# A change to a kernel

A Trainium2 kernel in raw Bass. Each change is traced through the code before it is run; then its result is given, and at the end why.

## The inputs

The reference program's inputs, by name, type and shape:

~~~text
x: float32 [16, 64, 256]
ctx_768: float32 [16, 1024, 192]
L0_xattn_Wq: float32 [256, 256]
L0_xattn_bq: float32 [256]
L0_xattn_Wk: float32 [256, 192]
L0_xattn_bk: float32 [256]
L0_xattn_Wv: float32 [256, 192]
L0_xattn_bv: float32 [256]
L0_attn_w_qkv: float32 [256, 768]
L0_attn_ln_w: float32 [256]
L0_attn_w_proj: float32 [256, 256]
L0_ffn_gate_w: float32 [8, 256]
L0_ffn_w1: float32 [8, 256, 704]
L0_ffn_w2: float32 [8, 704, 256]
L0_ffn_w3: float32 [8, 256, 704]
L0_ffn_sw1: float32 [256, 384]
L0_ffn_sw2: float32 [384, 256]
L0_ffn_sw3: float32 [256, 384]
L1_xattn_Wq: float32 [256, 256]
L1_xattn_bq: float32 [256]
L1_xattn_Wkv: float32 [512, 192]
L1_xattn_bkv: float32 [512]
L1_xattn_Wo: float32 [256, 256]
L1_xattn_bo: float32 [256]
L1_attn_attention_mask: int32 [4, 512]
L1_attn_ln_attn_g: float32 [256]
L1_attn_ln_attn_b: float32 [256]
L1_attn_Wq: float32 [256, 256]
L1_attn_bq: float32 [256]
L1_attn_Wk: float32 [256, 256]
L1_attn_bk: float32 [256]
L1_attn_Wv: float32 [256, 256]
L1_attn_bv: float32 [256]
L1_attn_ln_conv_g: float32 [256]
L1_attn_ln_conv_b: float32 [256]
L1_attn_conv_w: float32 [256, 64, 4]
L1_attn_conv_b: float32 [256]
L1_attn_ln_boom_g: float32 [256]
L1_attn_ln_boom_b: float32 [256]
L1_attn_Wb: float32 [1024, 256]
L1_attn_bb: float32 [1024]
L1_attn_Wu: float32 [256, 1024]
L1_attn_bu: float32 [256]
L1_ffn_router_W: float32 [256, 8]
L1_ffn_router_b: float32 [8]
L1_ffn_W1: float32 [8, 256, 1024]
L1_ffn_b1: float32 [8, 1024]
L1_ffn_W2: float32 [8, 1024, 256]
L1_ffn_b2: float32 [8, 256]
L2_xattn_Wq: float32 [256, 512]
L2_xattn_Wk: float32 [192, 512]
L2_xattn_Wv: float32 [192, 512]
L2_xattn_Wo: float32 [512, 256]
L2_xattn_bo: float32 [256]
L2_attn_theta_log: float32 [128]
L2_attn_nu_log: float32 [128]
L2_attn_gamma_log: float32 [128]
L2_attn_B_re: float32 [128, 256]
L2_attn_B_im: float32 [128, 256]
L2_attn_C_re: float32 [256, 128]
L2_attn_C_im: float32 [256, 128]
L2_attn_D: float32 [256]
L2_ffn_Wg: float32 [256, 8]
L2_ffn_bg: float32 [8]
L2_ffn_W1: float32 [8, 256, 1024]
L2_ffn_W2: float32 [8, 256, 1024]
L2_ffn_W3: float32 [8, 1024, 256]
L3_xattn_Wq: float32 [256, 512]
L3_xattn_Wk: float32 [192, 512]
L3_xattn_Wv: float32 [192, 512]
L3_xattn_Wo: float32 [512, 256]
L3_xattn_bo: float32 [256]
L3_attn_in_proj_w: float32 [256, 1024]
L3_attn_conv_w: float32 [512, 1, 3]
L3_attn_conv_b: float32 [512]
L3_attn_x_proj_w: float32 [512, 544]
L3_attn_dt_proj_w: float32 [512, 512]
L3_attn_dt_proj_b: float32 [512]
L3_attn_out_proj_w: float32 [512, 256]
L3_attn_A_log: float32 [512, 16]
L3_attn_D_param: float32 [512]
L3_ffn_k0: bool [512, 1024]
L3_ffn_k1: bool [1024, 1024]
L3_ffn_k2: bool [1024, 256]
L3_ffn_s0: float32 []
L3_ffn_s1: float32 []
L3_ffn_s2: float32 []
~~~

## The kernel

This version passes the check below. Parts that the changes do not touch are left out, as marked.

~~~python
import concourse.bass as bass
from concourse import mybir
from contextlib import ExitStack
F32 = mybir.dt.float32
F32R = mybir.dt.float32r
U8 = mybir.dt.uint8
I32 = mybir.dt.int32
ALU = mybir.AluOpType
ACT = mybir.ActivationFunctionType
AX = mybir.AxisListType
P = 128
B, S, D = 16, 64, 256
T = B * S
NT = T // P
DC = D // P
SK, CC = 1024, 192
C1 = CC - P
KT = SK // P
HALF = 512
HT = NT // 2
EPS = 1e-5
LANDINGS = ((0, 1), (2, 3), (4, 5), (6,), (7,))
LANDING = [n for n, tiles in enumerate(LANDINGS) for _ in tiles]
class Chip:
    SEMS = 36
    def __init__(self, nc):
        self.nc = nc
        self.sets = [[nc.alloc_semaphore(f"stage_{s}_{n}") for n in range(self.SEMS)] for s in range(2)]
# ... lines 29 to 34 stand in the diff
        self.gathered_early = [nc.alloc_semaphore(f"early_rows_gathered_{n}") for n in range(2)]
        self.moved = self.routed = 0
        self.up_bias_in = [nc.alloc_semaphore(f"up_bias_in_{n}") for n in range(2)]
        self.slots_cleared = nc.alloc_semaphore("slots_cleared")
        self.slots_scattered = nc.alloc_semaphore("slots_scattered")
        self.slots_gathered = [nc.alloc_semaphore(f"slots_gathered_{n}") for n in range(len(LANDINGS))]
        self.slots_gathered_early = [nc.alloc_semaphore(f"early_slots_gathered_{n}") for n in range(2)]
        self.far = nc.alloc_semaphore("weights_of_later_stages")
        self.far_loads = 0
        self.keys_in = [nc.alloc_semaphore(f"keys_in_{n}") for n in range(4)]
        self.context_in = [nc.alloc_semaphore(f"context_in_{n}") for n in range(4)]
        self.lam_ready, self.angle_ready = nc.alloc_semaphore("lambda_ready"), nc.alloc_semaphore("angle_ready")
        self.phase_steps = nc.alloc_semaphore("phase_steps")
        self.first_keys_in, self.first_context_in = nc.alloc_semaphore("first_keys_in"), nc.alloc_semaphore("first_context_in")
        self.first_keys = self.first_contexts = 0
        self.step_filled, self.step_copied = nc.alloc_semaphore("step_weights_filled"), nc.alloc_semaphore("step_weights_copied")
        self.step_kept = nc.alloc_semaphore("step_weights_kept")
        self.first_up_in = [nc.alloc_semaphore(f"first_experts_up_{n}") for n in range(2)]
        self.first_down_in = [nc.alloc_semaphore(f"first_experts_down_{n}") for n in range(2)]
    def load_far(self, sync, loads):
        for to, source in loads:
# ... lines 56 to 60 left out
class Stage:
    def __init__(self, chip):
        self.chip, self.nc = chip, chip.nc
        self.mine = list(chip.sets[chip.stages % 2])
        self.other = chip.sets[(chip.stages + 1) % 2]
# ... lines 66 to 73 left out
    def sbuf(self, *shape, dtype=F32):
        self.chip.names = n = self.chip.names + 1
        return self.stack.enter_context(self.nc.sbuf_tensor(f"buf{n}", list(shape), dtype))
    def psum(self, *shape):
        self.chip.names = n = self.chip.names + 1
        return self.stack.enter_context(self.nc.psum_tensor(f"acc{n}", list(shape), F32))
# ... lines 80 to 91 left out
    def __init__(self, eng, sem, base=0):
        self.eng, self.sem, self.base, self.n = eng, sem, base, 0
# ... lines 94 to 97 left out
class Statistics:
    def __init__(self, chip, st, src, twice=False, ahead=False):
        self.src, self.twice, self.n, self.ahead = src, twice, chip.norm, ahead
        self.measured, self.rooted = st.sems(2)
        self.raw = st.sbuf(P, NT, 6)
    def tile(self, dve, j):
        n = self.n
        if self.ahead and j == NT - 1:
            return
        dve.bn_stats(self.raw[:, j, :], self.src[:, j, :]).then_inc(self.measured, 1)
        dve.wait_ge(self.measured, 2 * j + 1)
        dve.bn_aggr(n.mv[:, j, :], self.raw[:, j, :]).then_inc(self.measured, 1)
    def close(self, dve):
# ... lines 111 to 115 left out
        if self.twice:
# ... lines 117 to 120 left out
        if self.twice:
# ... lines 122 to 126 left out
    def root(self, act):
# ... lines 128 to 134 left out
        if self.twice:
            act.wait_ge(self.measured, 2 * NT + 3)
            act.activation(n.std[:, :], n.var[:, :], ACT.Sqrt, bias=n.eps[:, 0:1]).then_inc(self.rooted, 1)
class Ahead:
    def __init__(self, chip, st, statistics, keep, tiles):
        self.chip, self.statistics, self.keep, self.tiles = chip, statistics, keep, tiles
        self.links = 0
        self.rooted, self.inverted, self.normed, self.turned = st.sems(4)
        chip.normed_tiles = tiles
# ... lines 144 to 175 left out
    def copy(self, act, acc, dst, gain=None):
        act.wait_ge(self.turned, 1)
        for c in range(DC):
            if gain is None:
                act.copy(dst[:, c, halves(0)], acc(c))
            else:
                act.activation(dst[:, c, halves(0)], acc(c), ACT.Identity, bias=gain[:, 1, c:c + 1], scale=gain[:, 0, c:c + 1])
class FirstHalf:
    def __init__(self, chip, st, statistics, keep, dst, banks):
        self.chip, self.statistics, self.keep, self.dst, self.banks = chip, statistics, keep, dst, banks
        self.scaled, self.by_act, self.by_dve, self.turned = st.sems(4)
        chip.normed_tiles = HT
# ... lines 188 to 194 left out
    def on_vector(self, dve, measure):
# ... lines 196 to 204 left out
        dve.tensor_copy(self.dst[:, 1, halves(0)], self.banks[1])
    def on_scalar(self, act):
# ... lines 207 to 222 left out
        act.copy(self.dst[:, 0, halves(0)], self.banks[0])
    def on_tensor(self, pe):
        for j, sem, value in ((0, self.by_act, 1), (1, self.by_act, 2), (2, self.by_dve, 1), (3, self.by_act, 3)):
            pe.wait_ge(sem, value)
            for c in range(DC):
                ins = pe.transpose(self.banks[c][:, tile(j)], self.keep[:, j, tile(c)], self.chip.ident[:, :])
# ... lines 229 to 231 left out
        self.chip, self.landed = chip, landed
    def one_tile(self, dve, c, X, j):
        chip, n = self.chip, self.chip.norm
# ... lines 235 to 262 left out
class StepWeights:
# ... lines 264 to 268 left out
    def products(self, pe, banks, units):
        C = 4
        for n in units:
            a, r = n // C, n % C
            ins = pe.matmul(banks[a][:, :], self.x_part[:, r, tile(a)], self.dt[:, r, :], start=(r == 0), stop=(r == C - 1))
            if r == C - 1:
                ins.then_inc(self.filled, 1)
    def keep(self, act, banks, out, dram, a):
        act.wait_ge(self.filled, a + 1)
        act.copy(out[:, a, :], banks[a][:, :]).then_inc(self.copied, 1)
# ... lines 279 to 304 left out
def normed_jobs(chip, src, keep, dst, ident, jobs, loads=(), gain=None, twice=False, sets=(), setup=None, early=None,
                at=None, then=None, nbanks=4, also=None, stats=None, own=None, each_half=None, rest_at=None, ahead=None, both=False):
    nc = chip.nc
    n = chip.norm
    first, chip.normed_tiles = chip.normed_tiles, 0
    late, chip.late = chip.late, None
    rstd, shift = (n.rstd2, n.shift2) if twice else (n.rstd, n.shift)
# ... lines 312 to 316 left out
    with Stage(chip) as st:
        turned = [[None if late and h == 0 else st.psum(P, HALF) for h in range(2)] for c in range(DC)]
        banks = [st.psum(P, HALF) for _ in range(nbanks)]
        (cleared, dve_normed, act_normed, features_turned, dve_copied, act_copied, prepared, filled, act_done, dve_done,
         steps, act_steps, last_measured, last_rooted) = st.sems(14)
        done = {"act": act_done, "dve": dve_done, "steps": steps, "act_steps": act_steps}
        early, then, at = early or {}, then or {}, at or {}
        statistics = Statistics(chip, st, stats, ahead=ahead is not None) if stats is not None else None
        next_norm = Ahead(chip, st, statistics, ahead, NT - 1) if ahead is not None else None
        features = Features(first, both, dve_copied, act_copied)
# ... lines 327 to 335 left out
        def turn_rest(pe):
            if first:
                turn_tiles(pe, range(HT, NT))
                if sets:
                    pe.wait_ge(cleared, len(sets))
        features.turn_rest = turn_rest
        work = own(st, turned, banks, features, act_steps, statistics, next_norm) if own is not None else {}
        turn, counts = [], {"act": 0, "dve": 0}
        for _, _, _, on, _ in jobs:
            counts[on] += 1
            turn.append(counts[on])
        if rest_at is None:
            rest_at = next((i for i, job in enumerate(jobs) if job[0]), len(jobs))
# ... lines 349 to 354 left out
        def copy_by_act(act, c, h):
            if gain is None:
                return act.copy(to(c, h), source(c, h))
            return act.activation(to(c, h), source(c, h), ACT.Identity, bias=gain[:, 1, c:c + 1], scale=gain[:, 0, c:c + 1])
# ... lines 359 to 372 left out
        def _(dve):
# ... lines 374 to 387 left out
            for buffer, value in sets:
# ... lines 389 to 394 left out
            for h in range(0 if first else 2):
                dve.wait_ge(features_turned, 4 * h + 4)
                if gain is None:
                    dve.tensor_copy(to(1, h), source(1, h)).then_inc(dve_copied, 1)
                else:
                    dve.tensor_scalar(to(1, h), source(1, h), gain[:, 0, 1:2], gain[:, 1, 1:2], ALU.mult, ALU.add
# ... lines 401 to 405 left out
            for i, (half, pairs, (r, w), on, write) in enumerate(jobs):
                if i in at.get("dve", {}):
                    at["dve"][i](dve, done)
                if on == "dve":
                    dve.wait_ge(filled, i + 1)
                    write(dve, banks[i % nbanks][rows(r), 0:w]).then_inc(dve_done, 1)
# ... lines 412 to 418 left out
        def _(act):
# ... lines 420 to 441 left out
            for i, (half, pairs, (r, w), on, write) in enumerate(jobs):
                if first and not late and i == rest_at:
# ... lines 444 to 446 left out
                if on == "act":
                    act.wait_ge(filled, i + 1)
                    write(act, banks[i % nbanks][rows(r), 0:w]).then_inc(act_done, 1)
            if "act" in then:
                then["act"](act, done)
            if next_norm:
                next_norm.wait_normed(act)
# ... lines 454 to 456 left out
        def _(pe):
            if not first:
                idle_products(chip, pe, banks[nbanks - 1], 1)
                turn_tiles(pe, range(NT))
                if sets:
                    pe.wait_ge(cleared, len(sets))
# ... lines 463 to 465 left out
            for i, (half, pairs, (r, w), on, write) in enumerate(jobs):
                if i == rest_at:
                    turn_rest(pe)
                if half + 1 > halves_in:
                    halves_in = half + 1
                    features.wait(pe, half)
# ... lines 472 to 474 left out
                for k, (lhsT, rhs) in enumerate(pairs):
                    ins = pe.matmul(banks[i % nbanks][rows(r), 0:w], lhsT, rhs, start=(k == 0),
# ... lines 477 to 482 left out
        if "pool" in work or next_norm:
            @block.gpsimd
            def _(pool):
                if "pool" in work:
                    work["pool"](pool)
                if next_norm:
                    next_norm.scale(pool)
def matmul_jobs(chip, jobs, loads, setup=None, nbanks=6, then=None, stats=None, twice=False, ahead=(), also=None, first=None,
                between=None):
    nc = chip.nc
    with Stage(chip) as st:
        banks = [st.psum(P, HALF) for _ in range(nbanks)]
        loaded, prepared, filled, act_done, dve_done, steps, act_steps, pool_steps = st.sems(8)
        done = {"act": act_done, "dve": dve_done, "steps": steps, "act_steps": act_steps, "pool_steps": pool_steps}
        then = then or {}
        turn, counts = [], {"act": 0, "dve": 0}
        for _, _, on, _ in jobs:
            counts[on] += 1
            turn.append(counts[on])
        statistics = Statistics(chip, st, stats, twice=twice) if stats is not None else None
# ... lines 503 to 514 left out
        def _(pe):
# ... lines 516 to 519 left out
            for n, (pairs, (r, w), on, write) in enumerate(jobs):
# ... lines 521 to 523 left out
                for k, (lhsT, rhs) in enumerate(pairs):
                    ins = pe.matmul(banks[n % nbanks][rows(r), 0:w], lhsT, rhs, start=(k == 0),
# ... lines 526 to 530 left out
        def _(act):
# ... lines 532 to 537 left out
            for n, (pairs, (r, w), on, write) in enumerate(jobs):
                if on == "act":
                    act.wait_ge(filled, n + 1)
                    write(act, banks[n % nbanks][rows(r), 0:w]).then_inc(act_done, 1)
# ... lines 542 to 546 left out
        def _(dve):
# ... lines 548 to 554 left out
            for n, (pairs, (r, w), on, write) in enumerate(jobs):
                if on == "dve":
                    dve.wait_ge(filled, n + 1)
                    write(dve, banks[n % nbanks][rows(r), 0:w]).then_inc(dve_done, 1)
# ... lines 559 to 573 left out
def copy_out(dst):
    def write(eng, acc):
        return eng.copy(dst, acc) if is_scalar_engine(eng) else eng.tensor_copy(dst, acc)
    return write
# ... lines 578 to 584 left out
class Phases:
    def __init__(self, chip, sb, w):
        self.chip = chip
# ... lines 588 to 591 left out
        self.loads = [(self.par[:, n:n + 1], w["L2_attn_" + x]) for n, x in enumerate(("theta_log", "nu_log", "gamma_log"))
                      ] + [(self.restart[:, :], w["L2_attn_restart"].partition_broadcast(P))]
# ... lines 594 to 596 left out
        chip, par = self.chip, self.par
# ... lines 598 to 642 left out
def lru(chip, X, xn, xnT, ident, w, front, ahead):
# ... lines 644 to 646 left out
    with ExitStack() as es:
        sb = buffers(chip, es)
# ... lines 649 to 655 left out
        def decays(act, done):
            act.activation(by_batch(decay[:, :]), ph.restart[:, :].unsqueeze(1).broadcast_to([P, B, S]), ACT.Copy,
                           scale=ph.size).then_inc(done["act_steps"], 1)
        def recurrence(st, turned, banks, features, act_steps, statistics, next_norm):
            driven, steps, turned_back, read_out, added = st.sems(5)
            out = [turned[n % 2][n // 2] for n in range(4)]
            def on_pe(pe):
                for h in range(2):
                    features.wait(pe, h)
                    for n, wt in enumerate((Bre, Bim)):
                        for k in range(DC):
                            ins = pe.matmul(banks[2 * h + n][:, :], wt[:, k, :], xnT[:, k, halves(h)], start=(k == 0),
                                            stop=(k == DC - 1))
                        ins.then_inc(driven, 1)
                        if h == 0 and n == 0:
                            features.turn_rest(pe)
# ... lines 672 to 684 left out
            def on_dve(dve):
                c = Chain(dve, steps)
                half = [P, B // 2, S]
                def table(t):
                    return t[:, 0:S].unsqueeze(1).broadcast_to(half)
                def times(to, value, t):
                    return dve.tensor_tensor(by_batch(to), by_batch(value), table(t), ALU.mult)
                for h in range(2):
                    re, im = banks[2 * h][:, :], banks[2 * h + 1][:, :]
# ... lines 694 to 701 left out
                    dve.wait_ge(act_steps, 1)
# ... lines 703 to 721 left out
            return {"pe": on_pe, "dve": on_dve, "sync": on_sync, "idle": banks[3]}
        normed_jobs(chip, X, xn, xnT, ident, [],
                    loads=[(Cre[:, :], w["C_re"]), (Cim[:, :], w["C_im"]), (Dd[:, :, :], w["D"])],
                    then={"act": decays}, stats=X, own=recurrence)
def front_views(chip, *shapes):
    views, at = [], 0
    for shape in shapes:
# ... lines 729 to 736 left out
        views.append(v)
        at += n
    return views
def buffers(chip, es):
    def sb(*shape, dtype=F32):
        chip.names = n = chip.names + 1
        return es.enter_context(chip.nc.sbuf_tensor(f"buf{n}", list(shape), dtype))
    return sb
def tile(j):
    return slice(j * P, (j + 1) * P)
# ... lines 747 to 749 left out
def binary_mlp(chip, X, xn, xnT, ident, w, front, ahead):
    F = 1024
    FC = F // P
    CHUNKS = 2 * FC
    with ExitStack() as es:
        sb = buffers(chip, es)
        W0, W1, W2 = chip.signs, sb(P, FC, F, dtype=F32R), sb(P, FC, D, dtype=F32R)
        upper, lower = [sb(P, FC, HALF, dtype=F32R) for _ in range(3)], [sb(P, FC, HALF, dtype=F32R) for _ in range(3)]
# ... lines 758 to 762 left out
        def home(c):
            return (0, 1, 2, 0)[c // FC], c % FC
        def mlp(st, turned, banks, features, act_steps, statistics, next_norm):
            (scaled, x_split, filled, evicted, rounded, split_by_dve, split_by_pool, bits_by_act, bits_by_dve,
             finished, stored) = st.sems(11)
            ring = banks + [turned[c][h] for c in range(DC) for h in range(2)]
# ... lines 769 to 776 left out
            def on_pe(pe):
                for g in range(4):
                    h = g // 2
                    if g % 2 == 0:
                        features.wait(pe, h)
                    if g == 1:
                        pe.wait_ge(x_split, 2 * DC)
                    for n, x in enumerate((x_upper, x_lower)):
                        if n and g % 2 == 0:
                            pe.wait_ge(x_split, DC * h + DC)
                        for c in range(4 * g, 4 * g + 4):
                            if n == 0 and c >= 8:
                                pe.wait_ge(evicted, c - 7)
                            for k in range(DC):
                                ins = pe.matmul(chunk_bank(c)[:, :], W0[:, k, tile(c % FC)], x[:, k, halves(h)],
# ... lines 792 to 794 left out
                for c in range(CHUNKS, 2 * CHUNKS):
                    h = c // FC - 2
                    pe.wait_ge(evicted, c - 7)
                    for k in range(FC):
                        if c == CHUNKS:
                            pe.wait_ge((bits_by_act, bits_by_dve)[k % 2], k // 2 + 1)
                        if c % FC == 0:
                            wait_split(pe, h * FC + k)
                        for n, x in enumerate((upper[h], lower[h])):
                            ins = pe.matmul(chunk_bank(c)[:, :], W1[:, k, tile(c % FC)], x[:, k, :],
                                            start=(k == 0 and n == 0), stop=(k == FC - 1 and n == 1))
                    ins.then_inc(filled, 1)
                pe.wait_ge(bits_by_act, FC // 2 + 2)
                for j in range(NT):
                    h = j // 4
                    pe.wait_ge(evicted, 2 * CHUNKS - 7 + j)
                    for k in range(FC):
                        c = CHUNKS + h * FC + k
                        if j % 4 == 0:
                            wait_split(pe, c)
                        for n, x in enumerate((upper[home(c)[0]], lower[home(c)[0]])):
                            ins = pe.matmul(chunk_bank(j)[:, 0:D], x[:, k, tile(j % 4)], W2[:, k, :],
                                            start=(k == 0 and n == 0), stop=(k == FC - 1 and n == 1))
                    ins.then_inc(filled, 1)
            def on_dve(dve):
# ... lines 820 to 823 left out
                for c in range(2 * CHUNKS):
# ... lines 825 to 831 left out
                    if c % 2 and c < FC:
# ... lines 833 to 837 left out
            def on_act(act, done):
                act.wait_ge(scaled, 2)
                for c in range(2 * CHUNKS):
# ... lines 841 to 846 left out
                    if c % 2 and c < FC:
# ... lines 848 to 869 left out
        def split_features(dve, h, turned, dve_copied, act_copied):
            dve.wait_ge(dve_copied, h + 1)
            for c in (1, 0):
                if c == 0:
                    dve.wait_ge(act_copied, h + 1)
                dve.tensor_tensor(x_lower[:, c, halves(h)], turned[c][h][:, :], x_upper[:, c, halves(h)].bitcast(F32), ALU.subtract
                                  ).then_inc(work["x_split"], 1)
        normed_jobs(chip, X, xn, x_upper, ident, [],
                    loads=[(sc[:, n:n + 1], w[f"s{n}"].partition_broadcast(P)) for n in range(3)],
                    each_half=split_features, own=mlp, then={"act": lambda act, done: work["act"](act, done)})
def conv_pool_mlp_front(chip, w):
    cw, cb, gains = front_views(chip, (DC, 4, P), (D,), (3, 2, DC))
    return (cw, cb, gains), [(cw[:, :, :, :], w["conv_w"]), (cb, w["conv_b"].partition_broadcast(P))] + [
        (gains[:, i, n, :], w[f"ln_{x}_{y}"]) for i, x in enumerate(("conv", "attn", "boom")) for n, y in enumerate("gb")]
def conv_pool_mlp(chip, X, xn, xnT, ident, w, front, ahead):
    K, F = 4, 1024
    FC = F // P
    PAD = K - 1
    cw, cb, gains = front
    with ExitStack() as es:
# ... lines 890 to 898 stand in the diff
            hp = ib(P, DC, B, S + PAD)
            def first_norm(act, done):
                n = chip.norm
                for j in range(NT):
                    act.activation(xn[:, j, :], X[:, j, :], ACT.Identity, bias=n.shift[:, j:j + 1],
                                   scale=n.rstd[:, j:j + 1]).then_inc(done["act_steps"], 1)
            def convolved(st, turned, banks, features, act_steps, statistics, next_norm):
                biased, filled, summed = st.sems(3)
                def on_pe(pe):
                    for j in range(NT):
                        if j % 4 == 0:
                            features.wait(pe, j // 4)
                        if j >= 4:
                            pe.wait_ge(summed, j - 3)
                        for c in range(DC):
                            for k in range(K):
                                for x in range(2):
                                    ins = pe.matmul(banks[j % 4][x * S:x * S + S, c * P:c * P + P],
                                                    hp[:, c, 2 * j + x, k:k + S], cw[:, c, k, :], start=(k == 0),
                                                    stop=(k == K - 1))
                        ins.then_inc(filled, 1)
                def on_dve(dve):
                    for j in range(NT):
                        dve.wait_ge(act_steps, j + 1)
                        dve.tensor_tensor(xn[:, j, :], xn[:, j, :], cb, ALU.add).then_inc(biased, 1)
                        dve.wait_ge(biased, j + 1)
                        dve.wait_ge(filled, j + 1)
                        dve.tensor_tensor(H[:, j, :], xn[:, j, :], banks[j % 4][:, 0:D], ALU.add).then_inc(summed, 1)
                        dve.wait_ge(summed, j + 1)
                        statistics.tile(dve, j)
                    chip.wait_far(dve)
                return {"pe": on_pe, "dve": on_dve, "idle": turned[1][1]}
# ... lines 931 to 938 stand in the diff
            v_sb, t_sb = [st.sbuf(P, D) for _ in range(3)], [st.sbuf(P, D) for _ in range(2)]
            acc_qk, acc_v = turned[0], turned[1]
            acc_pq, acc_pk = banks[0:2], banks[2:4]
            projected, evicted, queries_pooled, keyed, keys_pooled, valued, added = st.sems(7)
            def on_pe(pe):
                def project(j):
                    x = j % 2
                    if j < 2:
                        features.wait(pe, j)
                    else:
                        pe.wait_ge(evicted, 2 * j - 2)
                    for c in range(DC):
                        pe.matmul(acc_qk[x][:, :], aT[:, c, tile(j)], W[:, 0:2, c, :], start=(c == 0), stop=(c == DC - 1))
                    if j == 0:
                        features.turn_rest(pe)
                    for c in range(DC):
                        ins = pe.matmul(acc_v[x][:, 0:D], aT[:, c, tile(j)], W[:, 2, c, :], start=(c == 0),
                                        stop=(c == DC - 1))
                    ins.then_inc(projected, 1)
                def pool_queries(j):
# ... lines 959 to 969 left out
                for i in range(NT + 2):
                    if i < NT:
                        project(i)
                    if i == NT:
                        pe.wait_ge(evicted, 2 * NT - 2)
                        next_norm.turn(pe, lambda c, j: turned[c][0][:, tile(j)])
# ... lines 976 to 979 left out
            def on_dve(dve):
                def keep(j):
# ... lines 982 to 985 left out
                    dve.tensor_tensor(qk_sb[j % 2][:, :], acc_qk[j % 2][:, :], bqkv[:, 0:2 * D], ALU.add
# ... lines 987 to 989 left out
                    dve.tensor_tensor(v_sb[j % 3][:, :], acc_v[j % 2][:, 0:D], bqkv[:, 2 * D:3 * D], ALU.add
# ... lines 991 to 998 left out
                def by_values(j):
                    dve.wait_ge(keys_pooled, j + 1)
                    if j:
                        next_norm.invert(dve, j - 1)
# ... lines 1003 to 1007 left out
                    dve.tensor_tensor(H[:, j, :], H[:, j, :], t_sb[j % 2][:, :], ALU.add).then_inc(added, 1)
                    dve.wait_ge(added, j + 1)
                    statistics.tile(dve, j)
                for i in range(NT + 2):
                    if i < NT:
                        keep(i)
                    if 1 <= i <= NT:
                        by_keys(i - 1)
                    if i >= 2:
                        by_values(i - 2)
            def on_act(act):
                for j in range(NT - 2):
                    next_norm.root(act, j)
                next_norm.copy(act, lambda c: turned[c][0][:, :], aT, gains[:, 2])
                next_norm.root(act, NT - 2)
            work["act"] = on_act
            return {"pe": on_pe, "dve": on_dve, "idle": turned[1][1]}
        work = {}
        normed_jobs(chip, H, xn, aT, ident, [], gain=gains[:, 1], stats=H, ahead=xn, own=pooled,
                    then={"act": lambda act, done: work["act"](act)})
        g = sb(P, FC, T)
        jobs = []
        for h in range(2):
            for m in range(FC):
# ... lines 1032 to 1046 stand in the diff
    yield from range(first)
    if n - last > first:
        with eng.Fori(first, n - last) as i:
            yield i
    yield from range(n - last, n)
def later(step, least):
    return step >= least if isinstance(step, int) else True
def gate_products(chip, X, xn, xnT, ident, gate, gate_bias, logits, loads):
    jobs = []
    for j in range(NT):
        def write(eng, acc, j=j):
            if gate_bias is None:
                return eng.tensor_copy(logits[:, j, :], acc)
            return eng.tensor_tensor(logits[:, j, :], acc, gate_bias, ALU.add)
        jobs.append((j // 4, [(xnT[:, k, tile(j)], gate[:, k, :]) for k in range(DC)], (P, E), "dve", write))
    normed_jobs(chip, X, xn, xnT, ident, jobs, loads=loads, both=True, then={"dve": lambda dve, done: chip.wait_far(dve)})
class Choice:
    def __init__(self, sb, logits, K):
        self.logits, self.K = logits, K
        self.by_expert, self.all_by_expert, self.upto = sb(P, K, E, NT), sb(P, E, NT), sb(P, E, NT)
        self.picks = self.by_expert[:, :, :, :].rearrange("p k e j -> p k j e")
# ... lines 1068 to 1070 left out
    def choose(self, c, dve, descending):
        wide = [P, NT, E]
        for k in range(self.K):
# ... lines 1074 to 1080 left out
            c.link(dve.tensor_tensor(self.hit[:, :, :], left, most[:, :].unsqueeze(2).broadcast_to(wide), ALU.is_equal))
            c.link(dve.tensor_tensor(self.hit[:, :, :], self.hit[:, :, :],
                                     descending.unsqueeze(1).broadcast_to(wide), ALU.mult))
            c.link(dve.tensor_reduce(self.best[:, :], self.hit[:, :, :], AX.X, ALU.max))
            c.link(dve.tensor_tensor(self.picks[:, k, :, :], self.hit[:, :, :],
                                     self.best[:, :].unsqueeze(2).broadcast_to(wide), ALU.is_equal))
        if self.K == 2:
            c.link(dve.tensor_tensor(self.both, self.picks[:, 0, :, :], self.picks[:, 1, :, :], ALU.add))
    def order(self, c, dve, ascending):
        wide = [P, NT, E]
        c.link(dve.tensor_tensor(self.hit[:, :, :], self.both, ascending.unsqueeze(1).broadcast_to(wide), ALU.mult))
        c.link(dve.tensor_reduce(self.best[:, :], self.hit[:, :, :], AX.X, ALU.max))
        c.link(dve.tensor_tensor(self.picks[:, 0, :, :], self.hit[:, :, :],
                                 self.best[:, :].unsqueeze(2).broadcast_to(wide), ALU.is_equal))
# ... lines 1095 to 1101 left out
    def number(self, pe, acc, behind, ones):
        pe.matmul(acc, behind[:, :], self.chosen(), start=True, stop=False)
        return pe.matmul(acc, ones[:, :], self.upto_now(), start=False, stop=True)
    def rows(self, c, dve, row):
        wide = [P, self.K, NT, E]
        c.link(dve.tensor_tensor(self.part[:, :, :, :], self.picks[:, :, :, :],
                                 self.place[:, :, :].unsqueeze(1).broadcast_to(wide), ALU.mult))
        c.link(dve.tensor_reduce(row[:, :, :].rearrange("p k j -> p (k j)"),
                                 self.part[:, :, :, :].rearrange("p k j e -> p (k j) e"), AX.X, ALU.add))
    def shift(self, dve):
        return dve.tensor_tensor(self.rest[:, :, :], self.logits[:, :, :],
                                 self.top[:, :].unsqueeze(2).broadcast_to([P, NT, E]), ALU.subtract)
    def exponent(self, act):
        return act.activation(self.ex[:, :, :], self.rest[:, :, :], ACT.Exp)
    def weigh(self, c, dve, scale, over_all):
        K = self.K
        wide = [P, K, NT, E]
        c.link(dve.tensor_tensor(self.part[:, :, :, :], self.picks[:, :, :, :],
                                 self.ex[:, :, :].unsqueeze(1).broadcast_to(wide), ALU.mult))
# ... lines 1121 to 1127 left out
        c.link(dve.tensor_tensor(scale[:, :, :], scale[:, :, :], self.best[:, :].unsqueeze(1).broadcast_to([P, K, NT]),
                                 ALU.mult))
TILES = 26
def routing_tables(sb, w, first_rows=False):
# ... lines 1132 to 1135 left out
    return tables, [(t[:, :], w[n] if n == "behind" else w[n].partition_broadcast(P)) for n, t in tables.items()]
def routed_experts(chip, X, xn, xnT, ident, logits, K, tables, width, gated, loads_of, ahead, shared=None, step=None):
# ... lines 1138 to 1144 left out
    with ExitStack() as es:
        sb = buffers(chip, es)
# ... lines 1147 to 1150 left out
        ones, tile_expert, half = sb(P, P), sb(P, TILES), sb(1, 2)
# ... lines 1152 to 1154 left out
        def place(c, dve, pos, count):
            g = grid[:, 0:E * E].rearrange("p (a b) -> p a b", b=E)
            square = [P, E, E]
            c.link(dve.tensor_tensor(g, count.unsqueeze(2).broadcast_to(square),
                                     tile_rows[:, 0:E].unsqueeze(1).broadcast_to(square), ALU.is_gt))
            c.link(dve.tensor_reduce(tiles[:, :], g, AX.X, ALU.add))
            c.link(dve.tensor_tensor(g, lower[:, :].rearrange("p (a b) -> p a b", b=E),
                                     tiles[:, :].unsqueeze(1).broadcast_to(square), ALU.mult))
            c.link(dve.tensor_reduce(base[:, :], g, AX.X, ALU.add))
            c.link(dve.tensor_tensor(choice.place[:, :, :], pos, base[:, :].unsqueeze(1).broadcast_to([P, NT, E]), ALU.add))
            choice.rows(c, dve, row)
        def tabulate(c, dve):
# ... lines 1167 to 1173 left out
            c.link(dve.tensor_tensor(g, tile_rows[:, :].unsqueeze(2).broadcast_to(wide),
                                     base[:, :].unsqueeze(1).broadcast_to(wide), ALU.is_ge))
# ... lines 1176 to 1178 left out
        with Stage(chip) as st:
# ... lines 1180 to 1209 left out
            next_norm = FirstHalf(chip, st, statistics, xn, xnT, [a[:, :] for a in acc_up[0:DC]])
# ... lines 1211 to 1296 left out
            def _(pe):
# ... lines 1298 to 1311 left out
                def number():
                    pe.wait_ge(ranked, 1)
                    choice.number(pe, acc_pos, behind, ones)
                    pe.matmul(acc_count, ones[:, :], choice.upto[:, :, NT - 1], start=True, stop=True
# ... lines 1316 to 1377 left out
                next_norm.on_tensor(pe)
            @block.scalar
            def _(act):
# ... lines 1381 to 1429 left out
                next_norm.on_scalar(act)
            @block.vector
            def _(dve):
# ... lines 1433 to 1439 left out
                c.link(dve.memset(ones[:, :], 1.0))
# ... lines 1441 to 1502 left out
                next_norm.on_vector(dve, measure)
# ... lines 1504 to 1512 left out
        sb = buffers(chip, es)
# ... lines 1514 to 1526 left out
def top1_experts_front(chip, w):
    gate, gb = front_views(chip, (DC, E), (E,))
    return (gate, gb), [(gate[:, :, :], w["router_W"]), (gb, w["router_b"].rearrange("o e -> (o e)").partition_broadcast(P))]
def top1_experts(chip, X, xn, xnT, ident, w, front, ahead):
    gate, gb = front
    with ExitStack() as es:
        sb = buffers(chip, es)
# ... lines 1534 to 1536 left out
        def loads_of(x, e, Wup, Wdn, b_up, b_dn):
            one = bass.ds(e, 1)
            return ([(Wup[x][0][:, :, :], w["W1"][one].rearrange("o p k n -> p (o k) n"))],
                    [(b_up[x][:, :], w["b1"][one].rearrange("o p m -> p (o m)"))],
                    [(Wdn[x][:, :, :], w["W2"][one].rearrange("o p k n -> p (o k) n")),
                     (b_dn[x][:, :], w["b2"][one].rearrange("o d -> (o d)").partition_broadcast(P))])
        routed_experts(chip, X, xn, xnT, ident, logits, 1, tables, 1024, False, loads_of, ahead, step=chip.step_parts)
def capacity_experts_front(chip, w):
    gate, gb = front_views(chip, (DC, E), (E,))
    return (gate, gb), [(gate[:, :, :], w["Wg"]), (gb, w["bg"].rearrange("o e -> (o e)").partition_broadcast(P))]
# ... lines 1547 to 1549 left out
        self.chip, self.w = chip, w
# ... lines 1551 to 1557 left out
def capacity_experts(chip, X, xn, xnT, ident, w, front, ahead):
# ... lines 1559 to 1564 left out
    K = 2
    RING = 4
    with ExitStack() as es:
        sb = buffers(chip, es)
# ... lines 1569 to 1572 left out
        behind, ones, firsts = sb(P, P), sb(P, P), sb(P, 3 * E)
# ... lines 1574 to 1577 left out
        gate_products(chip, X, xn, xnT, ident, gate, gb, logits,
                      [(behind[:, :], w["behind"]), (firsts[:, :], w["firsts"].partition_broadcast(P)),
                       (descending[:, :], w["descending"].partition_broadcast(P)),
                       (restart[:, :], w["restart"].partition_broadcast(P)),
                       (first_rows[:, :, :].rearrange("p e r -> p (e r)"), w["first_rows"].partition_broadcast(P))])
        full = [P, NT, E]
        def place(c, dve, slot):
            c.link(dve.scalar_tensor_tensor(out=spill[:, :, :], in0=slot, scalar=CAP - 0.5,
                                            in1=firsts[:, E:2 * E].unsqueeze(1).broadcast_to(full),
                                            op0=ALU.is_gt, op1=ALU.mult))
            c.link(dve.tensor_tensor(choice.place[:, :, :], slot, spill[:, :, :], ALU.add))
            c.link(dve.tensor_tensor(choice.place[:, :, :], choice.place[:, :, :],
                                     firsts[:, 0:E].unsqueeze(1).broadcast_to(full), ALU.add))
# ... lines 1591 to 1595 left out
        with Stage(chip) as st:
# ... lines 1597 to 1614 left out
            next_norm = FirstHalf(chip, st, statistics, xn, xnT, [a.rearrange("p u r -> p (u r)") for a in acc_up[0:DC]])
# ... lines 1616 to 1668 left out
            def _(pe):
# ... lines 1670 to 1697 left out
                choice.number(pe, acc_pos, behind, ones).then_inc(numbered, 1)
# ... lines 1699 to 1831 left out
def one_head_xattn(chip, X, xn, xnT, ident, w, front, ahead):
# ... lines 1833 to 1835 left out
    with ExitStack() as es:
        sb = buffers(chip, es)
# ... lines 1838 to 1862 left out
        jobs = []
        for h in range(2):
            for m in range(DC):
                def write(eng, acc, m=m, h=h):
                    return eng.tensor_scalar(qT[:, m, halves(h)], acc, bq[:, m:m + 1], D ** -0.5, ALU.add, ALU.mult)
                jobs.append((h, [(Wq[:, k, tile(m)], xnT[:, k, halves(h)]) for k in range(DC)], (P, HALF), "dve", write))
        normed_jobs(chip, X, xn, xnT, ident, jobs, also=load_pairs(1), loads=chip.phases.loads,
                    then={"dve": lambda dve, done: chip.wait_far(dve)})
        jobs = []
# ... lines 1872 to 1878 left out
        matmul_jobs(chip, jobs, [], first=chip.phases.exponents,
                    then={"pool": lambda pool, done: chip.phases.angle(pool)}, also=load_pairs(2))
        with Stage(chip) as st:
# ... lines 1882 to 1894 left out
            next_norm = Ahead(chip, st, statistics, xn, 6)
# ... lines 1896 to 1978 left out
            def _(act):
# ... lines 1980 to 1998 left out
                next_norm.wait_normed(act)
# ... lines 2000 to 2044 left out
        statistics = Statistics(chip, st, X)
# ... lines 2046 to 2078 left out
def attend_eight(chip, X, xn, xnT, q0, q1, Wv0, Wv1, Wo, bias, first, w, ident, ahead):
    nc = chip.nc
    HEADS = 8
# ... lines 2082 to 2084 left out
    with Stage(chip) as st:
# ... lines 2086 to 2089 left out
        ones, inverse = st.sbuf(P, S), st.sbuf(P, HEADS // 2, P)
# ... lines 2091 to 2102 left out
        statistics = Statistics(chip, st, X, ahead=True)
        next_norm = Ahead(chip, st, statistics, xn, NT - 1)
# ... lines 2105 to 2125 left out
        def _(pool):
            pool.memset(ones[:, :], 1.0).then_inc(ones_ready, 1)
# ... lines 2128 to 2258 left out
        def _(act):
# ... lines 2260 to 2288 left out
            next_norm.wait_normed(act)
# ... lines 2290 to 2341 left out
def eight_head_xattn(chip, X, xn, xnT, ident, w, Wq, ahead):
    HEADS, DH = 8, 64
    INNER = HEADS * DH
    MC = INNER // P
    with ExitStack() as es:
        sb = buffers(chip, es)
# ... lines 2348 to 2357 left out
        with ExitStack() as inner:
# ... lines 2359 to 2361 left out
            for h in range(2):
                for m in range(MC):
                    def write(eng, acc, m=m, h=h):
# ... lines 2365 to 2375 left out
            for i in range(MC):
                for t, qd in enumerate((q0, q1)):
                    for h in range(2):
                        for e in range(2):
                            at = slice(e * DH, e * DH + DH)
                            def write(eng, acc, qd=qd, n=2 * i + e, h=h):
# ... lines 2382 to 2391 left out
def sixteen_head_xattn(chip, X, xn, xnT, ident, w, front, ahead):
    nc = chip.nc
    HEADS, DH = 16, 16
# ... lines 2395 to 2399 left out
    with ExitStack() as es:
        sb = buffers(chip, es)
# ... lines 2402 to 2405 left out
        own, shift = sb(P, 2 * DH), sb(P, DC, 2)
# ... lines 2407 to 2415 left out
        jobs = []
        for h in range(2):
            for m in range(DC):
                def write(eng, acc, m=m, h=h):
# ... lines 2420 to 2707 left out
def selective_scan(chip, X, xn, xnT, ident, w, front, ahead):
# ... lines 2709 to 2711 left out
    with ExitStack() as es:
        sb = buffers(chip, es)
# ... lines 2714 to 2723 left out
        with ExitStack() as inner:
# ... lines 2725 to 2727 left out
            for m0, h in ((0, 0), (0, 1), (C, 0), (C, 1)):
                for m in range(m0, m0 + C):
                    def write(eng, acc, m=m, h=h):
# ... lines 2731 to 2753 left out
            normed_jobs(chip, X, xn, xnT, ident, jobs,
                        loads=[(A[:, :, :], w["A_log"]), (Dp[:, :], w["D_param"]), (dtb[:, :], w["dt_proj_b"]),
                               (Wx[:, :, :], w["x_rows_w"]), (Wdt[:, :, :], chip.step_weights), (Wo[:, :, :], w["out_proj_w"])],
                        sets=[(up[:, :, :, 0:1], 0.0), (up[:, :, :, S + 1:S + 2], 0.0)],
                        rest_at=2, at={"act": {10: activate(0), 12: activate(1), 14: activate(2)}},
# ... lines 2759 to 3030 left out
        jobs = []
        for j in range(NT):
            def write(eng, acc, j=j):
# ... lines 3034 to 3041 left out
        matmul_jobs(chip, jobs, [], stats=X, ahead=ahead,
                    between={1 + n: first_signs(n % DC, n // DC) for n in range(4)})
# ... lines 3044 to 3046 left out
def local_attention(chip, X, xn, xnT, ident, w, W, ahead):
    nc = chip.nc
    DH = 16
    GROUPS = NT
    with ExitStack() as es:
        sb = buffers(chip, es)
        a, kT, v = sb(P, B, DC, 2, 2, S), sb(P, DC, T), sb(P, B, 8, 2 * DH)
        Wp, side, lnw, mask = sb(P, 4, D), sb(P, DC, 4), sb(P, DC), sb(P, 4)
        twice, causal = sb(P, P), sb(P, 8, S)
        late = []
        with ExitStack() as inner:
# ... lines 3058 to 3080 left out
            def scales(dve, done):
# ... lines 3082 to 3090 left out
                dve.wait_ge(done["act_steps"], 1)
# ... lines 3092 to 3094 left out
            def root(act, done):
                act.wait_ge(done["steps"], 4 * NT + 2)
                act.activation(std[:, :], ms[:, :], ACT.Sqrt).then_inc(done["act_steps"], 1)
# ... lines 3098 to 3101 left out
            normed_jobs(chip, X, xn, xnT, ident, jobs,
                        loads=[(Wp[:, :, :], w["w_proj"]), (mask[:, :], w["side"]), (lnw[:, :], w["ln_w"]),
                               (twice[:, :], w["twice"]), (causal[:, :, :], w["causal"])],
                        sets=[(v[:, :, :, DH:2 * DH], 0.0)], rest_at=3, at={"dve": {2 * NT + 8: scales}, "act": {2 * NT + 16: root}},
                        then={"act": scale_keys})
            for c in range(DC):
                chip.names += 1
                late.append(es.enter_context(nc.psum_tensor(f"acc{chip.names}", [P, HALF], F32)))
            with Stage(chip) as st:
                banks = [st.psum(P, HALF) for _ in range(6)]
# ... lines 3112 to 3150 left out
        with Stage(chip) as st:
# ... lines 3152 to 3282 left out
            def _(dve):
# ... lines 3284 to 3293 left out
                def normalise(g):
# ... lines 3295 to 3300 left out
                    dve.tensor_tensor(t, t, n[:, :].unsqueeze(2).broadcast_to([P, 16, S]), ALU.mult).then_inc(normed, 1)
# ... lines 3302 to 3314 left out
def program(nc, w, out, stages):
    chip = Chip(nc)
    with ExitStack() as es:
        X = es.enter_context(nc.sbuf_tensor("x_tokens", [P, NT, D], F32))
        xn = es.enter_context(nc.sbuf_tensor("xn_tokens", [P, NT, D], F32))
        xnT = es.enter_context(nc.sbuf_tensor("xn_features", [P, DC, T], F32))
        ident = es.enter_context(nc.sbuf_tensor("identity", [P, P], F32))
        zeros = chip.zeros = es.enter_context(nc.sbuf_tensor("zeros", [P, D], F32))
        chip.sent_rows = nc.dram_tensor("rows_sent", [TILES * P, D], F32, kind="Internal").ap()
        chip.done_rows = nc.dram_tensor("rows_done", [TILES * P, D], F32, kind="Internal").ap()
        slots = E * int(T / E * 1.25)
        chip.slots_sent = nc.dram_tensor("slots_sent", [slots + E * T, D], F32, kind="Internal").ap()
        chip.slots_done = nc.dram_tensor("slots_done", [slots + 1, D], F32, kind="Internal").ap()
        chip.slots_early = nc.dram_tensor("slots_early", [slots - slots // E + 1, D], F32, kind="Internal").ap()
        chip.sent, chip.done = (r.rearrange("(n p) d -> n p d", p=P) for r in (chip.sent_rows, chip.done_rows))
        chip.norm = Norm(buffers(chip, es))
        chip.late_rows = es.enter_context(nc.sbuf_tensor("late_rows", [P, HT, D], F32))
        chip.row_int = es.enter_context(nc.sbuf_tensor("row_int", [P, 2, NT], I32))
        chip.late_scale = es.enter_context(nc.sbuf_tensor("late_scale", [P, HT], F32))
        chip.phases = Phases(chip, buffers(chip, es), w)
        chip.front = es.enter_context(nc.sbuf_tensor("first_weights", [P, FRONT], F32))
        def sub(prefix):
            own = {k[len(prefix):]: v for k, v in w.items() if k.startswith(prefix)}
            return {**own, "ctx": w["ctx"], "ctxT": w["ctxT"], "x": w["x"], "identity": w["identity"]}
        fronts = [FRONTS[s](chip, sub(s + "_")) for s in stages] + [((), [])]
        chip.first_loads = fronts[0][1]
        chip.ident = ident
        chip.out = out
        chip.step_weights = nc.dram_tensor("step_weights", [P, 4, HALF], F32, kind="Internal").ap()
# ... lines 3344 to 3362 left out
def layouts(inputs):
# ... lines 3364 to 3429 left out
    own = (np.arange(P)[:, None] // S == np.arange(2)[None]).astype(np.float32)
# ... lines 3431 to 3441 left out
    o[q + "twice"] = np.tile(np.eye(S, dtype=np.float32), (2, 2))
# ... lines 3443 to 3499 left out
~~~

## The check

Each version is built for the chip and then run in the instruction-level simulator with its race detector on. The run must end, and the outputs must be finite and agree with the reference within bounds. A version can fail by a data race, a semaphore race, a deadlock, NaN or inf, wrong values, a read of memory that it has not written, or a refusal by the build. The simulator fills memory that was never written with NaN and refuses most reads of bytes that still belong to an earlier tile.

## Change 1, to the kernel above

~~~diff
--- before.py
+++ after.py
@@ -29,6 +29,7 @@
         self.stages = self.names = self.normed_tiles = 0
         self.late = None
         self.folded = nc.alloc_semaphore("residual_folded")
+        self.last_bias_added = nc.alloc_semaphore("last_bias_added")
         self.rows_cleared = nc.alloc_semaphore("rows_cleared")
         self.scattered = nc.alloc_semaphore("rows_scattered")
         self.gathered = [nc.alloc_semaphore(f"rows_gathered_{n}") for n in range(len(LANDINGS))]
@@ -890,9 +891,8 @@
         sb = buffers(chip, es)
         H = sb(P, NT, D)
         aT = sb(P, DC, T)
-        ones = sb(1, P)
         Wb, Wu, W = sb(P, DC, F), sb(P, FC, D), sb(P, 3, DC, D)
-        bqkv, bb, bu = sb(P, 3 * D), sb(P, FC), sb(1, D)
+        bqkv, bb, bu = sb(P, 3 * D), sb(P, FC), sb(P, D)
         means = sb(P, P)
         with ExitStack() as inner:
             ib = buffers(chip, inner)
@@ -931,8 +931,8 @@
             normed_jobs(chip, X, H, lambda c, h: hp[:, c, h * 8:h * 8 + 8, PAD:], ident, [],
                         loads=[(W[:, n, :, :], w["W" + x]) for n, x in enumerate("qkv")] +
                         [(bqkv[:, :], w["bqkv"].partition_broadcast(P)), (means[:, :], w["means"]), (Wb[:, :, :], w["Wb"]),
-                         (Wu[:, :, :], w["Wu"]), (bb[:, :], w["bb"]), (bu[:, :], w["bu"])],
-                        gain=gains[:, 0], twice=True, sets=[(hp[:, :, :, 0:PAD], 0.0), (ones[:, :], 1.0)],
+                         (Wu[:, :, :], w["Wu"]), (bb[:, :], w["bb"]), (bu[:, :], w["bu"].rearrange("o d -> (o d)").partition_broadcast(P))],
+                        gain=gains[:, 0], twice=True, sets=[(hp[:, :, :, 0:PAD], 0.0)],
                         then={"act": first_norm}, stats=H, own=convolved)
         def pooled(st, turned, banks, features, act_steps, statistics, next_norm):
             qk_sb, r_sb = [st.sbuf(P, 2 * D) for _ in range(2)], [st.sbuf(P, D) for _ in range(2)]
@@ -1032,15 +1032,19 @@
                 def write(eng, acc, m=m, h=h):
                     return eng.activation(g[:, m, halves(h)], acc, ACT.Gelu, bias=bb[:, m:m + 1])
                 jobs.append((h, [(Wb[:, c, tile(m)], aT[:, c, halves(h)]) for c in range(DC)], (P, HALF), "act", write))
-        normed_jobs(chip, H, xn, aT, ident, jobs, gain=gains[:, 2], rest_at=2)
+        def add_bias(st, turned, banks, features, act_steps, statistics, next_norm):
+            return {"pool": lambda pool: pool.tensor_tensor(X[:, :, :], X[:, :, :], bu[:, :].unsqueeze(1).broadcast_to([P, NT, D]), ALU.add
+                                                                ).then_inc(chip.last_bias_added, 1)}
+        normed_jobs(chip, H, xn, aT, ident, jobs, gain=gains[:, 2], rest_at=2, own=add_bias)
         jobs = []
         for j in range(NT):
             def write(eng, acc, j=j):
+                if j == 0:
+                    eng.wait_ge(chip.last_bias_added, 1)
                 eng.tensor_tensor(X[:, j, :], X[:, j, :], H[:, j, :], ALU.add).then_inc(chip.folded, 1)
                 eng.wait_ge(chip.folded, j + 1)
                 return eng.tensor_tensor(X[:, j, :], X[:, j, :], acc, ALU.add)
-            jobs.append(([(g[:, k, tile(j)], Wu[:, k, :]) for k in range(FC)] + [(ones[:, :], bu[:, :])],
-                         (P, D), "dve", write))
+            jobs.append(([(g[:, k, tile(j)], Wu[:, k, :]) for k in range(FC)], (P, D), "dve", write))
         matmul_jobs(chip, jobs, [], stats=X, ahead=ahead)
 E = 8
 def peeled(eng, n, first=1, last=0):
~~~

### Trace

1. The hunks in order.
 - `Chip.__init__` gains one chip-level semaphore, `last_bias_added`.
 - In `conv_pool_mlp`, `ones = sb(1, P)` goes, and `bu` grows from `sb(1, D)` to `sb(P, D)`.
 - The load of `bu` becomes a partition broadcast, and `sets` loses `(ones[:, :], 1.0)`.
 - The third `normed_jobs` call gets `own=add_bias`, one Pool `tensor_tensor` over `X` `[128, 8, 256]`.
 - The last `matmul_jobs` gets a wait in `write` at `j == 0`, and each job loses its ninth pair `(ones, bu)`.

2. Semaphore count. The two sets hold 2 * 36 = 72. The chip-level ones printed in `Chip.__init__` come to fewer than 60, counting the five-element and four-element lists. One more stays below the 256 on the core, of which some are reserved. Names are unique: no other printed semaphore is `last_bias_added`.

3. Space. A tile of one partition reserves its bytes on all 128 partitions, so `bu` costs 256 * 4 = 1024 bytes per partition both before and after. `ones` gave back 128 * 4 = 512 bytes. The total falls.

4. Shape of the new load. The old load `(bu[:, :], w["bu"])` filled a `[1, 256]` tile, so `w["bu"]` is `[1, 256]`. `rearrange("o d -> (o d)")` gives `[256]`, and `partition_broadcast(P)` gives `[128, 256]`, equal to `bu[:, :]`. `top1_experts_front` builds its `gb` source by the same form from an `o e` tensor. The source repeats, the destination names each element once, and the Trainium skill's DMA page allows a repeated source.

5. Does Pool read `bu` before it lands? The load belongs to the first `normed_jobs` call of the layer and the read to the third. The same list carries `bqkv`, read by DVE in the second call (`bqkv[:, 0:2 * D]`), and `Wb`, read by PE in the third. The wait for the list is in lines left out. What is printed is that `convolved` ends its DVE work with `chip.wait_far(dve)`, and that the list is handed to that earlier stage as a whole. The `bu` entry keeps its position and remains one DMA, so any count formed from the list length is unchanged. Pool is a new reader engine, which depends on the end of a stage joining all engines. No printed line breaks the order.

6. The removed set. `sets` has length 1 instead of 2. PE waits by `pe.wait_ge(cleared, len(sets))`, and DVE runs `for buffer, value in sets`. Both sides follow the same list: one memset of `hp[:, :, :, 0:PAD]`, target 1. The wait is not left at 2.

7. Is `ones` still named anywhere in this function? `convolved` uses `hp`, `cw`, `cb`; `project` uses `aT` and `W`; DVE uses `bqkv`. The remaining printed use was the removed pair. `pool_queries` is partly left out, but the function has a separate `means` for its pooling. A leftover use there would be an undefined name, and none is printed.

8. How does `normed_jobs` take the new `own`? The call is `own(st, turned, banks, features, act_steps, statistics, next_norm)`, seven arguments, and `add_bias` has seven parameters. It returns a dictionary with only `"pool"`. Here `ahead` is None, so `next_norm` is None, and `if "pool" in work or next_norm:` opens the gpsimd block, runs `work["pool"](pool)`, then skips `scale`. With no `own`, `work` is `{}`, and the job loops ran in that form before, so the keys `"pe"`, `"dve"` and `"idle"` cannot be required by an unguarded lookup on that path. Whether some unseen line tests `own` itself instead of a key cannot be read; the printed test is by key.

9. Is the Pool operand form legal? `X` and `bu` are both SBUF, so the bar on Pool touching PSUM does not apply. Output and in0 are `[128, 8, 256]` fp32. in1 is `bu[:, :].unsqueeze(1).broadcast_to([P, NT, D])`, `[128, 8, 256]` with a middle step of 0; its partitions come from dim 0. The output equals in0 exactly, element on element, so there is no shifted overlap. It is Pool's only printed instruction in this stage, so within the stage the GPSIMD page's warning about one core reading what another wrote in the preceding Pool instruction has nothing to bite on. Each core also handles the same partitions for reading and writing.

10. Who else touches `X` during that stage? The call is `normed_jobs(chip, H, xn, aT, ...)`: source `H`, kept rows `xn`, destination `aT`. The sixteen jobs read `Wb` and `aT` and write `g`. `stats` is not given. The second call also uses `H` as source and statistics. `X` was last read in the first call, by `first_norm` on ACT (`act.activation(xn[:, j, :], X[:, j, :], ...)`), with `act_steps` reaching 8 and DVE waiting `act_steps >= j + 1` up to 8 before it finishes. Two stages separate that from the Pool write. No conflicting access stands beside it. Sharing a port with DVE makes one engine block; it does not change data.

11. The consumer, by hand.
 - Job 0 on DVE: `filled >= 1`, then `last_bias_added >= 1`, then `X[:, 0, :] += H[:, 0, :]` with `folded` to 1, wait 1, then `X[:, 0, :] += acc`, with `dve_done` to 1.
 - Job 4: no bias wait, but it is later on the same DVE queue, past the wait of job 0; `folded` goes to 5 and is awaited at 5.
 - Job 7: `folded` 8.
 The single Pool instruction covers all eight tiles, so one increment on its completion covers every `j`. The GPSIMD page puts completion at data landed for all eight cores.

12. Can the wait hang or be met wrongly? Pool's instruction waits on nothing inside its stage, and its stage precedes this one. The semaphore has one increment and one wait. It is not in `chip.sets`, so the alternating sets do not name it. The layer would have to run twice to make it stale; `folded` counts from `j + 1` absolutely, so that single use is already a property of the code.

13. Are all job writers on DVE? Each job is `(pairs, (P, D), "dve", write)`, so `j == 0` is the first user of `X`. `statistics.tile` on `X` belongs to DVE and acts on finished tiles. An early reader of `X` before job 0 would need to be in left-out lines, and even that would come after the previous stage.

14. The matmul group. Pairs drop from 9 to 8 for each `j`. `start=(k == 0)` still opens the group, and the stop condition at the cut line is formed in the loop over `pairs`. In `normed_jobs` and `matmul_jobs` the increments follow the last `ins`. With k = 0..7 the bank `[128, 256]` is written and accumulated normally.

15. Values. Before: X + H + (g·Wu + bu). After: (X + bu) + H + g·Wu. The bias is added once for every token and feature, because `bu` is broadcast over partitions (tokens) and tiles. `H` and its norm never see `bu`, as before. Only fp32 rounding order differs.

16. Weighing. Nothing printed yields a race, a hang or wrong values. The riskiest new access is Pool's read-modify-write of all of `X`, closed towards the consumer by `eng.wait_ge(chip.last_bias_added, 1)` and towards earlier readers by the intervening stages. The remaining doubt lies in unseen handling of `own` beside real jobs and the unseen wait for the loads. The forecast is a pass.

Verdict before the run: it passes the check (chance of passing: 88 in 100).

### Result

The version passed the check.

## Why change 1 passed

A near version failed with a data race:

~~~text
RaceCondition: Single-core race (core 0)
READ(x_tokens) without proper synchronization with prior op WRITE(x_tokens) which is Pool instruction #271, but this READ is only synchronized with Pool instructions through #270.
Prior Instruction I-12122 :  PL TensorTensor out=[dt.float32@x_tokens_set:[[2048, 128], [1, 2048]]] in=[dt.float32@x_tokens_set:[[2048, 128], [1, 2048]], dt.float32@buf264_set:[[256, 128], [0, 8], [1, 256]]] op=AluOpType.add 
[cut]
~~~

From that version to this one:

~~~diff
--- before.py
+++ after.py
@@ -30,4 +30,5 @@
         self.late = None
         self.folded = nc.alloc_semaphore("residual_folded")
+        self.last_bias_added = nc.alloc_semaphore("last_bias_added")
         self.rows_cleared = nc.alloc_semaphore("rows_cleared")
         self.scattered = nc.alloc_semaphore("rows_scattered")
@@ -1033,9 +1034,12 @@
                 jobs.append((h, [(Wb[:, c, tile(m)], aT[:, c, halves(h)]) for c in range(DC)], (P, HALF), "act", write))
         def add_bias(st, turned, banks, features, act_steps, statistics, next_norm):
-            return {"pool": lambda pool: pool.tensor_tensor(X[:, :, :], X[:, :, :], bu[:, :].unsqueeze(1).broadcast_to([P, NT, D]), ALU.add)}
+            return {"pool": lambda pool: pool.tensor_tensor(X[:, :, :], X[:, :, :], bu[:, :].unsqueeze(1).broadcast_to([P, NT, D]), ALU.add
+                                                                ).then_inc(chip.last_bias_added, 1)}
         normed_jobs(chip, H, xn, aT, ident, jobs, gain=gains[:, 2], rest_at=2, own=add_bias)
         jobs = []
         for j in range(NT):
             def write(eng, acc, j=j):
+                if j == 0:
+                    eng.wait_ge(chip.last_bias_added, 1)
                 eng.tensor_tensor(X[:, j, :], X[:, j, :], H[:, j, :], ALU.add).then_inc(chip.folded, 1)
                 eng.wait_ge(chip.folded, j + 1)
~~~

The riskiest place is the handoff of `X` from Pool to DVE. In the third `normed_jobs` stage one Pool `tensor_tensor` rewrites all eight tiles. In the following `matmul_jobs` stage, DVE reads `X[:, j, :]`.

The near version had the same Pool add with neither `.then_inc(chip.last_bias_added, 1)` nor the wait. Its message names the write, Pool instruction #271 (I-12122), and says that a READ of `x_tokens` was synchronized with Pool only through #270. So, in the checker's account, the stage change did not cover the completion of the last Pool instruction. The reader is not named; it is likely DVE's first add at `j == 0`, and `buf264` is likely `bu`.

In this version the increment sits on the add itself, and `eng.wait_ge(chip.last_bias_added, 1)` stands before the first read of `X` in `write`. All eight jobs are on `"dve"`, so tiles 1 to 7 come behind that wait. One instruction writes every tile, so the value 1 suffices.

The deciding rule, that the read must be synchronized with the write, comes from the message. The GPSIMD page of the Trainium skill adds that completion gates what waits on the instruction's semaphore, and for writes means data landed. No run on a chip is shown.

The trace in hindsight. The forecast was right. Step 11 decided it: the increment on the single Pool add, and DVE's wait before tile 0.

Step 10 is false in "Two stages separate that from the Pool write": `first_norm` is in the first call and the add in the third, so one whole stage, the second call, lies between.

Step 13 is false as a safeguard in "even that would come after the previous stage": the near version's read also came after that stage and raced with Pool #271.

Step 5 leaned on the end of a stage joining all engines. As a general rule that does not hold: by the near version's message, the stage change left Pool's last instruction uncovered. Step 5 also rested on left-out load waits, step 8 on unseen handling of `own`, and step 14 on cut lines for the stop flag and increments. The pass shows, for the simulator only, that the load of `bu`, the new `own` and the shorter groups work here.

To carry over. When a change adds a Pool write as the last Pool work of a stage and another engine reads that buffer in the next stage, check that a wait or an explicit drain covers the write before the reader's first access, as the increment on the write and the reader's wait do here, instead of trusting the stage change.
